# Two-layer relational graph network over 100000 nodes and 50000 edges

A Trainium2 kernel in raw Bass, and a series of changes to it. Each change is traced through the code, then its result is given.

The kernel streams 25 blocks of 4096 node rows, with 32 nodes of 64 features in each of 128 partitions, and later 28 groups of edges. SP moves blocks between DRAM and parity-indexed slots of `arena`. DVE normalises rows, ACT does squares, square roots and PSUM copies, and PE transposes pairs of nodes and multiplies by the weights in eight PSUM banks. The Pool queue gathers and scatters edge rows. Order that an engine's own queue does not give comes from counted semaphores such as `A["g1"]`, `A["xu"]` and `prep`, which each consumer waits for before it reads or reuses a buffer.

## The inputs

The reference program's inputs, by name, type and shape:

~~~text
x: float32 [100000, 64]
src: int32 [50000]
dst: int32 [50000]
edge_attr_64: float32 [50000, 64]
edge_type_32: int32 [50000]
L0_gnn_W1: float32 [64, 128]
L0_gnn_b1: float32 [128]
L0_gnn_W2: float32 [128, 64]
L0_gnn_b2: float32 [64]
L1_gnn_relation_weight: float32 [32, 64, 64]
L1_gnn_res_w1: float32 [64, 64]
L1_gnn_res_w2: float32 [64, 64]
~~~

## The kernel

This version passes the check below. Parts that the changes do not touch are left out, as marked.

~~~python
from contextlib import ExitStack
import concourse.bass as bass
from concourse import mybir
ALU = mybir.AluOpType
ACT = mybir.ActivationFunctionType
AX = mybir.AxisListType
F32 = mybir.dt.float32
F16 = mybir.dt.float16
I32 = mybir.dt.int32
P = 128
N = 100000
E = 50000
D = 64
HID = 128
R = 32
EPS = 1e-5
CB = 32
BROWS = P * CB
NB = -(-N // BROWS)
NPAD = NB * BROWS
KN = NB * CB
BW = CB * D
TAIL_P = (N - (NB - 1) * BROWS) // CB
TAIL_SPLIT = TAIL_P // 16 * 16
KE = 392
EFULL = E // KE
ETAIL = E - EFULL * KE
GT = 14
GE = KE // GT
EPAD = P * KE
ESPLIT = 112
KS = 424
GS = 4
NGS = KS // GS
RW = 2 * D + 2
MW = D + 1
WW = RW + MW
KEY_PAD = 1 << 20
SKIP = 1 << 20
SLOT_SKIP = 1 << 23
ROW_SKIP = 1 << 21
FAR = 1e30
TINY = 1e-30
MM = 512
GW = GT * D
def after(eng, sem, value):
    if isinstance(value, int) and value <= 0:
        return
    eng.wait_ge(sem, value)
def known(value, at_least, below):
    return not isinstance(value, int) or at_least <= value < below
class Order:
    def __init__(self, eng, sem):
        self.eng, self.sem, self.n = eng, sem, 0
    def did(self, ins):
        ins.then_inc(self.sem, 1)
        self.n += 1
    def wait(self):
        self.eng.wait_ge(self.sem, self.n)
    def do(self, ins):
        self.did(ins)
        self.wait()
def build(nc, x, src, dst, eattr, etype, w1, b1, w2, b2, relw, rw1, rw2, out):
    with ExitStack() as ctx:
        def sb(name, shape, dt=F32):
            return ctx.enter_context(nc.sbuf_tensor(name, shape, dt))
        def sem(name):
            return ctx.enter_context(nc.semaphore(name))
        def sem2(name):
            return [sem(name + "_even"), sem(name + "_odd")]
        def sems(prefix, names):
            return {k: sem(f"{prefix}_{k}") for k in names.split()}
        g0_t = nc.dram_tensor("g0_by_node", (NPAD, D), F32).ap()
        g1_t = nc.dram_tensor("g1_by_node", (NPAD, D), F32).ap()
        x1_t = nc.dram_tensor("x1_by_node", (NPAD, D), F32).ap()
        h_t = nc.dram_tensor("h_by_node", (NPAD, D), F32).ap()
        xd_t = nc.dram_tensor("x_of_destination", (EPAD, D), F32).ap()
        g1d_t = nc.dram_tensor("g1_of_destination", (EPAD, D), F32).ap()
        x1d_t = nc.dram_tensor("x1_of_destination", (EPAD, D), F32).ap()
        hd_t = nc.dram_tensor("h_of_destination", (EPAD, D), F32).ap()
        slot_t = nc.dram_tensor("slot_rows", (P * KS, RW), F32).ap()
        edge_t = nc.dram_tensor("edge_rows", (1 + EPAD, MW), F32).ap()
# ... lines 83 to 98 left out
        dinv2_e = sb("dinv2_e", [P, KE])
        tmp_a = sb("tmp_a", [P, KE + 1])
        tmp_b = sb("tmp_b", [P, KE + 1])
        tmp_i = sb("tmp_i", [P, KE], I32)
        tmp_j = sb("tmp_j", [P, KE], I32)
        lo_key = sb("lo_key", [P, KE])
        hi_key = sb("hi_key", [P, KE])
        pos = sb("pos", [P, KE])
        onesk = sb("onesk", [P, KE])
        cnt = sb("cnt", [P, 6, R])
        cnti = sb("cnti", [P, 2, R], I32)
        rel_no = sb("rel_no", [P, R])
        tile_no = sb("tile_no", [1, KS])
        tile_reli = sb("tile_reli", [1, KS], I32)
        w1_sb = sb("w1_sb", [P, HID])
        w2_sb = sb("w2_sb", [P, D])
        b1_sb = sb("b1_sb", [P, 1])
        b2_sb = sb("b2_sb", [P, D])
        res_in = sb("res_in", [P, P])
        res_sb = sb("res_sb", [P, P])
        res1_sb = sb("res1_sb", [P, P])
        stat = sb("stat", [P, 2, 6, CB])
        estat = sb("estat", [P, 6, GT])
        rden = sb("rden", [P, 2, GT])
        smax = sb("smax", [P, 2])
        src_idx = sb("src_idx", [P, 2, GT], I32)
        out_idx = sb("out_idx", [P, 2, GT], I32)
        slot_idx = sb("slot_idx", [P, 2, GS], I32)
        slot_e = sb("slot_e", [P, 2, GS])
        fix_i = sb("fix_i", [P, 1], I32)
        fix_s = sb("fix_s", [P, 12])
        last_i = sb("last_i", [P, 1], I32)
        hsum = sb("hsum", [P, MW])
        fix_sum = sb("fix_sum", [P, MW])
        fix_x = sb("fix_x", [P, D])
        fix_c = sb("fix_c", [P, D])
# ... lines 135 to 137 left out
        fix_h = sb("fix_h", [P, D])
        fix_two = sb("fix_two", [P, P])
        fix_t = sb("fix_t", [P, P])
        fix_hid = sb("fix_hid", [P, P])
# ... lines 142 to 150 left out
        banks = ctx.enter_context(nc.psum_tensor("banks", [P, 8, MM], F32))
        def part(buffer, at, shape, dt=F32):
            n = 1
            for k in shape:
                n *= k
            words = buffer[:, at:at + (n + 1) // 2] if dt == F16 else buffer[:, at:at + n]
            words = words if dt == F32 else words.bitcast(dt)
            if len(shape) == 1:
                return words
            if len(shape) == 2:
                return words.rearrange("p (a b) -> p a b", b=shape[1])
            return words.rearrange("p (a b c) -> p a b c", b=shape[1], c=shape[2])
# ... lines 163 to 166 left out
        ZW = KS * RW // 16
# ... lines 168 to 183 left out
        seen = part(chain, 2 * P, [2 * P])
        def slot(k):
            return arena[:, k * BW:(k + 1) * BW]
        def eslot(k, n=1):
            return ebuf[:, k * GW:(k + n) * GW]
        def cols(ap):
            return ap.rearrange("p (c f) -> p c f", f=D)
        def bank(k, n=1):
            return banks[:, k:k + n, :].rearrange("p a b -> p (a b)")
        def wide(ap, c, f=D):
            return ap.unsqueeze(2).to_broadcast([P, c, f])
        def b2_over(c):
            return b2_sb[:].unsqueeze(1).to_broadcast([P, c, D])
        filled, loaded, consts = sem("filled"), sem("inputs_loaded"), sem("pool_constants")
# ... lines 198 to 203 left out
        A = sems("a", "rows centered square std g turned at h relu u g1 xu x1")
        a_in, a_g0, a_g1, a_x1 = sem2("a_x_loaded"), sem2("a_g0_stored"), sem2("a_g1_stored"), sem2("a_x1_stored")
        B = sems("b", "rows centered square std h turned t o low leaky out")
# ... lines 207 to 229 left out
        ALL = 16 * GT * (GE // 2)
        STORES = [16 * (NB // 2 + 1), 16 * (NB // 2)]
        FIX_1_STEPS = 13
        N_LOADS = 9 + 3 + 9
        block = ctx.enter_context(nc.Block())
        def row_steps(s, n, k):
            return s["steps"] * n + s["first"] + k
# ... lines 237 to 242 left out
        def over_blocks(eng, step):
            step(0, 0, 0)
            step(1, 1, 0)
            with eng.Fori(1, NB // 2) as i:
                step(2 * i, 0, i)
                step(2 * i + 1, 1, i)
            step(NB - 1, 0, NB // 2)
            step(NB, 1, NB // 2)
# ... lines 251 to 272 left out
        def features_in(u, kind):
            u0 = (GE - 1 - ETAIL // GT) // 2
            return 32 * (u + 1) if kind == "none" else 32 * u0 + 48 * (u + 1 - u0)
        def group(table, g):
            return table.rearrange("(p t) f -> p (t f)", p=P)[:, bass.ds(g * GW, GW)]
        def rows(table, b, parts=P, first=0):
            if isinstance(b, int):
                at = b * BROWS + first * CB
                return table[at:at + parts * CB, :].rearrange("(p c) f -> p (c f)", c=CB)
            return table[bass.ds(b * BROWS, BROWS), :].rearrange("(p c) f -> p (c f)", c=CB)
        def move_block(eng, dram, here, b, signal, store):
            parts = [(0, P)]
            if isinstance(b, int) and b == NB - 1 and dram.shape[0] == N:
                parts = [(0, TAIL_SPLIT), (TAIL_SPLIT, TAIL_P)]
            for lo, hi in parts:
                there, mine = rows(dram, b, hi - lo, lo), here[lo:hi, :]
                eng.dma_start(there if store else mine, mine if store else there).then_inc(signal, 16)
        def all_landed(eng, signals, counts):
            for q in range(2):
                eng.wait_ge(signals[q], counts[q] if isinstance(counts, list) else counts)
        @block.sync
        def _(sp):
            count = [0]
            def load(to, of):
                sp.dma_start(to, of).then_inc(loaded, 16)
                count[0] += 1
            def load_edges(tile, vec):
                full = vec[0:EFULL * KE].rearrange("(p t) -> p t", t=KE)
                load(tile[0:ESPLIT, 0:KE], full[0:ESPLIT, :])
                load(tile[ESPLIT:EFULL, 0:KE], full[ESPLIT:EFULL, :])
                load(tile[EFULL:P, 0:ETAIL], vec[EFULL * KE:E].unsqueeze(0))
            sp.wait_ge(filled, 1)
            load_edges(dsti, dst)
            load_edges(tmp_j, etype)
            load_edges(srci, src)
            ctx.enter_context(nc.allow_non_contiguous_dma(reason="one number in each partition"))
            later = dst[KE:EFULL * KE].rearrange("(p t) -> p t", t=KE)
            load(dsti[0:ESPLIT, KE:KE + 1], later[0:ESPLIT, 0:1])
            load(dsti[ESPLIT:EFULL - 1, KE:KE + 1], later[ESPLIT:EFULL - 1, 0:1])
            load(dsti[EFULL - 1:EFULL, KE:KE + 1], dst[EFULL * KE:EFULL * KE + 1].unsqueeze(0))
            load(w1_sb[0:D, :], w1)
            load(w1_sb[D:P, :], w1)
            load(w2_sb[:], w2)
            load(b1_sb[:], b1.unsqueeze(1))
            load(b2_sb[:], b2.partition_broadcast(P))
            load(res_in[0:D, 0:D], rw1)
            load(res_in[D:P, D:P], rw2)
            load(fix_two[0:D, 0:D], rw1)
            load(fix_two[D:P, D:P], rw1)
            assert count[0] == N_LOADS, count[0]
            lanes = slot_t.rearrange("(l s) w -> l (s w)", l=P)
            for k in range(16):
                sp.dma_start(lanes[:, k * ZW:(k + 1) * ZW], zero).then_inc(zeroed, 16)
            pads = edge_t[E + 1:EPAD + 1, :].rearrange("(l s) w -> l (s w)", s=2)
            sp.dma_start(pads, zero[0:(EPAD - E) // 2, 0:2 * MW]).then_inc(zeroed, 16)
            sp.wait_ge(zeroed, 16 * 17)
            def load_a(b, q):
                after(sp, A["x1"], 2 * (b - 1))
                move_block(sp, x, slot(q), b, a_in[q], store=False)
            def step_a(b, q, u):
                if known(b, 0, NB - 1):
                    load_a(b + 1, 1 - q)
                if known(b, 0, NB):
                    sp.wait_ge(A["g"], b + 1)
                    move_block(sp, g0_t, slot(6 + q), b, a_g0[q], store=True)
                if known(b, 1, NB + 1):
                    sp.wait_ge(A["g1"], 4 * b)
                    move_block(sp, g1_t, slot(9 - q), b - 1, a_g1[1 - q], store=True)
                    sp.wait_ge(A["x1"], 2 * b)
                    move_block(sp, x1_t, slot(11 - q), b - 1, a_x1[1 - q], store=True)
            def over_a():
                step_a(0, 0, 0)
                step_a(1, 1, 0)
                with sp.Fori(1, NB // 2 - 1) as i:
                    step_a(2 * i, 0, i)
                    step_a(2 * i + 1, 1, i)
                for b in range(NB - 3, NB + 1):
                    step_a(b, b % 2, b // 2)
            load_a(0, 0)
            over_a()
            all_landed(sp, a_g0, STORES)
            all_landed(sp, a_g1, STORES)
            all_landed(sp, a_x1, STORES)
            all_landed(sp, x_kept, 16 * (GE // 2))
            def load_e1(g, q):
                after(sp, e1["centered"], g - 1)
                sp.dma_start(eslot(q), group(xd_t, g)).then_inc(e1_x[q], 16)
            def load_b(b, q):
                after(sp, B["out"], 4 * (b - 1))
                move_block(sp, x1_t, slot(q), b, b_in[q], store=False)
            def step_e1(g, q, u):
                if known(g, 0, GE - 1):
                    load_e1(g + 1, 1 - q)
                if known(g, 0, NB - 1):
                    load_b(g + 1, 1 - q)
                if known(g, 0, NB):
                    sp.wait_ge(B["h"], g + 1)
                    move_block(sp, h_t, slot(6 + q), g, b_h[q], store=True)
                if known(g, 1, GE + 1):
                    sp.wait_ge(e1["g1"], 2 * g)
                    sp.dma_start(group(g1d_t, g - 1), eslot(8 - q)).then_inc(e1_kept[1 - q], 16)
                if known(g, 1, NB + 1):
                    sp.wait_ge(B["out"], 4 * g)
                    move_block(sp, out, slot(9 - q), g - 1, b_out[1 - q], store=True)
# ... lines 377 to 385 left out
            def load_e2(g, q):
                after(sp, e2["h"], g - 1)
                sp.dma_start(eslot(q), group(xd_t, g)).then_inc(e2_in[q], 16)
                sp.dma_start(eslot(2 + q), group(g1d_t, g)).then_inc(e2_in[q], 16)
# ... lines 390 to 405 left out
            def load_perm(s, q, u, kind):
# ... lines 407 to 411 left out
                for lo, hi in ((0, ESPLIT), (ESPLIT, EFULL)):
                    sp.dma_start(perm_rows[lo:hi, q, :, 0:D], by_edge[lo:hi, bass.ds(g * GT, GT), :]).then_inc(c_ef[q], 16)
                if kind == "whole":
                    sp.dma_start(perm_rows[EFULL:P, q, :, 0:D],
# ... lines 416 to 421 left out
            def load_slots(j, q, u):
                after(sp, rel_sent[q], 16 * GS * u)
                by_lane = slot_t.rearrange("(l s) w -> l s w", l=P)
                sp.dma_start(slot_w[:, q, :, 0:RW], by_lane[:, bass.ds(j * GS, GS), :]).then_inc(rel_in[q], 16)
# ... lines 426 to 437 left out
            def load_f(g, q, u):
                after(sp, f["out"], 4 * (g - 1))
                sp.dma_start(eslot(q), group(hd_t, g)).then_inc(f_in[q], 16)
                sp.dma_start(eslot(2 + q), group(x1d_t, g)).then_inc(f_in[q], 16)
            over_groups(sp, load_f)
        @block.vector
        def _(dve):
            v = nc.vector
            tt, ts, stt = v.tensor_tensor, v.tensor_scalar, v.scalar_tensor_tensor
            def link(ins, signal, n):
                ins.then_inc(signal, 1)
                dve.wait_ge(signal, n)
            o = Order(dve, prep)
# ... lines 451 to 491 left out
               ALU.add).then_inc(deg_read, 1)
            dve.wait_ge(deg_root, 1)
            link(v.reciprocal(dinv, degs[:, 1, :]), dinv_ready, 1)
            def centre(s, n, st, c, xin, xc):
                link(v.tensor_reduce(st[:, 0, :], cols(xin), AX.X, ALU.add), s["rows"], row_steps(s, n, 1))
                link(ts(st[:, 1, :], st[:, 0, :], 1.0 / D, None, ALU.mult), s["rows"], row_steps(s, n, 2))
                tt(cols(xc), cols(xin), wide(st[:, 1, :], c), ALU.subtract).then_inc(s["centered"], 1)
            def deviation(s, n, st, sq):
                dve.wait_ge(s["square"], n + 1)
                link(v.tensor_reduce(st[:, 5, :], cols(sq), AX.X, ALU.add), s["rows"], row_steps(s, n, 3))
                ts(st[:, 2, :], st[:, 5, :], 1.0 / D, EPS, ALU.mult, ALU.add).then_inc(s["rows"], 1)
                dve.wait_ge(s["std"], n + 1)
                link(v.reciprocal(st[:, 4, :], st[:, 3, :]), s["rows"], row_steps(s, n, 5))
            def relu_times(to, xc, factor, c):
                return stt(out=cols(to), in0=cols(xc), scalar=0.0, in1=wide(factor, c), op0=ALU.max, op1=ALU.mult)
            def half_a(b, q, u, z):
                at = slice(z * CB // 2, (z + 1) * CB // 2)
                dve.wait_ge(A["g1"], 4 * b + 2 * z + 2)
                if z == 0:
                    after(dve, a_x1[q], 16 * u)
                x1 = cols(slot(10 + q))[:, at, :]
                link(tt(x1, cols(slot(8 + q))[:, at, :], cols(slot(q))[:, at, :], ALU.add), A["xu"], 2 * b + z + 1)
                tt(x1, x1, b2_over(CB // 2), ALU.add).then_inc(A["x1"], 1)
            def step_a(b, q, u):
                st = stat[:, q]
                if known(b, 0, NB):
                    dve.wait_ge(a_in[q], 16 * (u + 1) + (16 if isinstance(b, int) and b == NB - 1 else 0))
                    centre(A, b, st, CB, slot(q), slot(2 + q))
                if known(b, 1, NB + 1):
                    half_a(b - 1, 1 - q, u - (1 - q), 0)
                if known(b, 0, NB):
                    deviation(A, b, st, slot(4 + q))
                    link(tt(st[:, 5, :], st[:, 4, :], dinv[:, bass.ds(b * CB, CB)], ALU.mult), A["rows"], row_steps(A, b, 6))
                    after(dve, a_g0[q], 16 * u)
                    relu_times(slot(6 + q), slot(2 + q), st[:, 5, :], CB).then_inc(A["g"], 1)
                if known(b, 1, NB + 1):
                    half_a(b - 1, 1 - q, u - (1 - q), 1)
            over_blocks(dve, step_a)
            o.did(tt(same[:, 1:KE], key[:, 1:KE], key[:, 0:KE - 1], ALU.is_equal))
            o.did(ts(head[:], key[:, 0:KE], key[:, 0:1], None, ALU.is_equal))
            o.did(tt(tmp_a[:, 0:KE], key[:, 1:KE + 1], key[:, 0:KE], ALU.is_equal))
            o.did(ts(diag[:], ident[:], key[:, 0:1], None, ALU.mult))
            at_step["first keys"] = o.n
            o.wait()
            o.do(tt(tmp_b[:, 0:KE], tmp_a[:, 0:KE], head[:], ALU.max))
            o.did(stt(out=outi[:], in0=tmp_b[:, 0:KE], scalar=float(SKIP), in1=key[:, 0:KE], op0=ALU.mult, op1=ALU.add))
            o.do(tt(fix_s[:, 0:1], key[:, KE:KE + 1], key[:, 0:1], ALU.is_equal))
            o.did(stt(out=fix_i[:], in0=fix_s[:, 0:1], scalar=float(SKIP), in1=key[:, 0:1], op0=ALU.mult, op1=ALU.add))
            o.did(ts(last_i[:], key[:, KE - 1:KE], float(N - 1), None, ALU.min))
            o.do(v.tensor_tensor_scan(out=tmp_a[:, 0:KE], data0=same[:, 0:KE], data1=onesk[:], initial=0.0,
                                      op0=ALU.mult, op1=ALU.add))
            o.do(v.tensor_copy(fix_s[:, 2:3], tmp_a[:, KE - 1:KE]))
            o.do(ts(tmp_a[:, 0:KE], tmp_a[:, 0:KE], 1.0, None, ALU.add))
            at_step["edge degrees"] = o.n
            o.did(v.tensor_reduce(fix_s[:, 3:4], head[:], AX.X, ALU.add))
            dve.wait_ge(prep_pe, 1)
            o.did(v.tensor_copy(first_row[:], bank(0)[:, 0:P]))
            o.did(v.tensor_copy(res_sb[:], bank(0)[:, P:2 * P]))
            o.did(v.tensor_copy(res1_sb[:], bank(0)[:, 2 * P:3 * P]))
            o.wait()
            o.do(stt(out=carry[:], in0=first_row[:], scalar=key[:, KE - 1:KE], in1=upper[:], op0=ALU.is_equal, op1=ALU.mult))
            at_step["carry"] = o.n
            dve.wait_ge(prep_act, 1)
            o.do(v.reciprocal(dinv_e[:], tmp_b[:, 0:KE]))
            o.do(tt(dinv2_e[:], dinv_e[:], dinv_e[:], ALU.mult))
            dve.wait_ge(prep_pe, 2)
            o.do(tt(fix_s[:, 4:5], bank(0)[:, 0:1], fix_s[:, 3:4], ALU.add))
            o.do(ts(fix_s[:, 5:6], fix_s[:, 4:5], 1.0, None, ALU.add))
            at_step["fix degrees"] = o.n
            dve.wait_ge(prep_act, 2)
            o.do(v.reciprocal(fix_s[:, 7:8], fix_s[:, 6:7]))
            def sum_group(s, g, q, width):
                for k in range(GT):
                    t = g * GT + k
# ... lines 566 to 572 left out
            def clear(n):
                v.memset(rows_e[:, 1, GT - 1, :], 0.0).then_inc(cleared, 1)
                v.memset(hsum[:], 0.0).then_inc(cleared, 1)
                dve.wait_ge(cleared, 2 * n)
# ... lines 577 to 585 left out
            def e1_keep(g, q, u, c):
# ... lines 587 to 591 left out
                tt(cols(eslot(7 + q))[:, 8 * c:8 * c + w, :], cols(bank(6)[:, 0:w * D]),
                   wide(dinv_e[:, bass.ds(g * GT + 8 * c, w)], w), ALU.mult).then_inc(e1["g1"], 1)
            def quad_b(b, q, u, z):
                n = 4 * b + z
# ... lines 596 to 600 left out
                link(tt(leaky, bank(4 + z % 2), low, ALU.max), B["leaky"], n + 1)
                tt(cols(slot(8 + q))[:, at, :], cols(leaky), cols(slot(q))[:, at, :], ALU.add).then_inc(B["out"], 1)
            def step_e1(g, q, u):
                st = stat[:, q]
                if known(g, 0, GE):
                    dve.wait_ge(e1_x[q], 16 * (u + 1))
                    centre(e1, g, estat[:], GT, eslot(q), eslot(2))
                if known(g, 0, NB):
                    dve.wait_ge(b_in[q], 16 * (u + 1))
                    centre(B, g, st, CB, slot(q), slot(2 + q))
                if known(g, 0, GE):
                    deviation(e1, g, estat[:], eslot(3))
                    link(tt(estat[:, 5, :], estat[:, 4, :], dinv2_e[:, bass.ds(g * GT, GT)], ALU.mult), e1["rows"], row_steps(e1, g, 6))
                    relu_times(eslot(4), eslot(2), estat[:, 5, :], GT).then_inc(e1["rows"], 1)
                if known(g, 0, NB):
                    deviation(B, g, st, slot(4 + q))
                    after(dve, b_h[q], 16 * u)
                    relu_times(slot(6 + q), slot(2 + q), st[:, 4, :], CB).then_inc(B["h"], 1)
                if known(g, 0, GE):
                    dve.wait_ge(e1["rows"], row_steps(e1, g, 7))
                    e1_part(g, q, u)
                before = (g - 1, 1 - q, u - (1 - q))
                if known(g, 1, GE + 1):
                    e1_keep(*before, 0)
                if known(g, 1, NB + 1):
                    quad_b(*before, 0)
                    quad_b(*before, 1)
                if known(g, 1, GE + 1):
                    e1_keep(*before, 1)
                if known(g, 1, NB + 1):
                    quad_b(*before, 2)
                    quad_b(*before, 3)
# ... lines 633 to 676 left out
            def place(r, done):
# ... lines 678 to 681 left out
                link(tt(tmp_a[:, 0:KE], tmp_a[:, 0:KE], tmp_b[:, 0:KE], ALU.mult), sort, done + 3)
                tt(pos[:], pos[:], tmp_a[:, 0:KE], ALU.add).then_inc(sort, 1)
            for r in range(GE, R):
                place(r, o.n)
# ... lines 686 to 728 left out
            def step_perm(s, q, u, kind):
# ... lines 730 to 735 left out
                for j in range(GT):
# ... lines 737 to 742 left out
                    stt(out=perm_rows[:, q, k, D + 2:RW], in0=later, scalar=goes_on[:, bass.ds(g * GT + k, 1)],
                        in1=cols(eslot(2))[:, k, :], op0=ALU.mult, op1=ALU.add).then_inc(c["hf"], 1)
            over_perm(dve, step_perm)
            o.did(v.tensor_copy(tile_rel[0:1, 0, :], tile_no[:]))
# ... lines 747 to 811 left out
            def step_f(g, q, u):
# ... lines 813 to 818 left out
                if known(g, 0, GE):
# ... lines 820 to 825 left out
                    two = eslot(4, 2).rearrange("p (k f) -> p k f", f=P)
                    tt(two[:, :, 0:D], cols(eslot(q)), cols(eslot(6)), ALU.add).then_inc(f["plus"], 1)
                    tt(two[:, :, D:P], cols(eslot(q)), cols(eslot(6)), ALU.mult).then_inc(f["times"], 1)
            over_groups(dve, step_f)
            step_f(GE, 0, GE // 2)
# ... lines 831 to 845 left out
        def _(pool):
# ... lines 847 to 853 left out
            def alone():
                pool.sem_inc(waits_over["pool"], 1)
            def scatter(table, idx, of, bound, signal):
                pool.indirect_dma_start(out=table[:, :], out_offset=bass.IndirectOffsetOnAxis(ap=idx, axis=0),
                                        in_=of, in_offset=None, bounds_check=bound,
                                        oob_is_err=False).then_inc(signal, 16)
            def gather(to, table, idx, signal):
                pool.indirect_dma_start(out=to, out_offset=None, in_=table[:, :],
                                        in_offset=bass.IndirectOffsetOnAxis(ap=idx, axis=0)).then_inc(signal, 16)
# ... lines 863 to 871 left out
            def keep_x(g, q, u):
                pool.wait_ge(x_got[q], 16 * GT * (u + 1))
                alone()
                pool.dma_start(group(xd_t, g), eslot(q)).then_inc(x_kept[q], 16)
# ... lines 876 to 891 left out
            def send(table, idx_ready, sent, g, q, of):
                pool.wait_ge(idx_ready, g + 1)
                alone()
                for k in range(GT):
                    scatter(table, out_idx[:, q, k:k + 1], cols(of)[:, k, :], N - 1, sent[q])
            def send_fix(n, table, row):
                pool.wait_ge(fix["ve"], at_step[f"fix {n}"])
                scatter(table, fix_i[:, 0:1], row[:], N - 1, fix["sent"])
            def send_e1(g, q, u):
                pool.wait_ge(e1["g1"], 2 * (g + 1))
                send(g1_t, e1_out, e1_sent, g, q, eslot(7 + q))
            def step_e1(g, q, u):
                get(e1, e1_src, e1_got, g0_t, g, q, u)
                if known(g, 2, GE):
                    send_e1(g - 2, q, u - 1)
# ... lines 907 to 917 left out
            def send_e2(g, q, u):
                pool.wait_ge(e2["h"], g + 1)
                send(h_t, e2_out, e2_sent, g, q, eslot(6 + q))
# ... lines 921 to 964 left out
            def send_f(g, q, u):
                pool.wait_ge(f["out"], 4 * (g + 1))
                send(out, f_out, f_sent, g, q, eslot(7 + q))
# ... lines 968 to 972 left out
        def _(act):
# ... lines 974 to 981 left out
            def root(s, n, st):
                act.wait_ge(s["rows"], row_steps(s, n, 4))
                activation(st[:, 3, :], st[:, 2, :], ACT.Sqrt).then_inc(s["std"], 1)
            def quad_a(b, q, u, z):
                n = 4 * b + z
                act.wait_ge(A["turned"], n + 1)
                after(act, A["h"], n - 1)
                copy(part(chain, z % 2 * MM, [MM]), bank(z % 2)).then_inc(A["at"], 1)
                act.wait_ge(A["h"], n + 1)
                after(act, A["u"], n - 1)
                activation(part(chain, 2 * MM + z % 2 * 2 * MM, [2 * MM]), bank(2 + z % 2 * 2, 2), ACT.Relu,
                           bias=b1_sb[:, 0:1]).then_inc(A["relu"], 1)
                act.wait_ge(A["u"], n + 1)
                if z == 0:
                    after(act, a_g1[q], 16 * u)
                    after(act, A["xu"], 2 * (b - 1))
                copy(slot(8 + q)[:, z * MM:(z + 1) * MM], bank(6 + z % 2)).then_inc(A["g1"], 1)
            def step_a(b, q, u):
                before = (b - 1, 1 - q, u - (1 - q))
                if known(b, 0, NB):
                    square(A, b, slot(2 + q), slot(4 + q))
                if known(b, 1, NB + 1):
                    quad_a(*before, 0)
                    quad_a(*before, 1)
                if known(b, 0, NB):
                    root(A, b, stat[:, q])
                if known(b, 1, NB + 1):
                    quad_a(*before, 2)
                    quad_a(*before, 3)
            over_blocks(act, step_a)
            act.wait_ge(prep, at_step["edge degrees"])
            activation(tmp_b[:, 0:KE], tmp_a[:, 0:KE], ACT.Sqrt).then_inc(prep_act, 1)
            act.wait_ge(prep, at_step["fix degrees"])
            activation(fix_s[:, 6:7], fix_s[:, 5:6], ACT.Sqrt).then_inc(prep_act, 1)
            def index(ring, of, g, q, signal):
                copy(ring[:, q, :], of[:, bass.ds(g * GT, GT)]).then_inc(signal, 1)
# ... lines 1018 to 1040 left out
            def step_e1(g, q, u):
                if known(g, 0, GE - 1):
                    after(act, e1_got[1 - q], 16 * GT * (u + q))
                    index(src_idx, meta[:, :, 0], g + 1, 1 - q, e1_src)
                if known(g, 1, GE + 1):
                    after(act, e1_sent[1 - q], 16 * GT * (u - (1 - q)))
                    index(out_idx, outi, g - 1, 1 - q, e1_out)
                if known(g, 0, GE):
                    square(e1, g, eslot(2), eslot(3))
                if known(g, 0, NB):
                    square(B, g, slot(2 + q), slot(4 + q))
                if known(g, 0, GE):
                    root(e1, g, estat[:])
                if known(g, 0, NB):
                    root(B, g, stat[:, q])
                one, two = known(g, 1, GE + 1), known(g, 1, NB + 1)
                for name, c in (("e_turn", 0), ("b_turn", 0), ("e_relu", 0), ("b_low", 0), ("b_turn", 1), ("e_turn", 1),
                                ("b_low", 1), ("b_turn", 2), ("e_relu", 1), ("b_low", 2), ("b_turn", 3), ("b_low", 3)):
                    if name == "e_turn" and one:
                        e1_turn(g - 1, c)
                    if name == "e_relu" and one:
                        e1_relu(g - 1, c)
                    if name == "b_turn" and two:
                        b_turn(g - 1, c)
                    if name == "b_low" and two:
                        b_low(g - 1, c)
            over_both(act, step_e1)
            act.wait_ge(fix["ve"], at_step["variance 0"])
            activation(fix_s[:, 10:11], fix_s[:, 9:10], ACT.Sqrt).then_inc(fix["act"], 1)
            act.wait_ge(fix["pe"], 2)
            copy(fix_t[0:D, :], bank(1)[0:D, 0:P]).then_inc(fix["act"], 1)
# ... lines 1072 to 1090 left out
            act.wait_ge(fix["ve"], at_step["variance 1"])
            activation(fix_s[:, 10:11], fix_s[:, 9:10], ACT.Sqrt).then_inc(fix["act"], 1)
            all_landed(act, e2_sent, ALL)
            act.wait_ge(sort, at_step["slot rows"])
            def step_perm(s, q, u, kind):
                g = GE - 1 - s
# ... lines 1097 to 1100 left out
            def rel_turn(j, q):
                act.wait_ge(rel["turned"], j + 1)
                after(act, rel["tr"], j - 1)
                copy(slot_ht[:, q], bank(q).rearrange("p (k s) -> p k s", s=P)).then_inc(rel["ht"], 1)
            def rel_tanh(j, q):
                act.wait_ge(rel["z"], j + 1)
                after(act, rel["q"], j - 1)
                activation(slot_th[:, q], slot_z[:, q], ACT.Tanh).then_inc(rel["th"], 1)
# ... lines 1109 to 1115 left out
            act.wait_ge(soft, at_step["exponents"])
            activation(tmp_a[:, 0:KE], tmp_b[:, 0:KE], ACT.Exp).then_inc(soft_exp, 1)
            act.wait_ge(soft_exp, 1)
            all_landed(act, c_sent, ALL)
            edge_rows = arena[:].rearrange("p (t w) -> p t w", w=MW)
            def weigh(g, q):
                after(act, f["head"], GT * (g - 1))
                for k in range(GT):
                    t = g * GT + k
                    activation(rows_g[:, q, k, :], edge_rows[:, bass.ds(t, 1), :].rearrange("p a w -> p (a w)"), ACT.Copy,
                               scale=tmp_a[:, bass.ds(t, 1)]).then_inc(f["weighted"], 1)
            def f_post(g, c):
                n, w = 4 * g + c, min(4, GT - 4 * c) * P
# ... lines 1129 to 1156 left out
        def _(pe):
# ... lines 1158 to 1160 left out
            def count(t, k):
# ... lines 1162 to 1165 left out
                matmul(banks[:, 1, 0:KN // 2], lo_hot[:, k % 4, :], hi_hot[:, k % 4, KN // 2:KN],
                       start=first, stop=last, skip_group_check=True).then_inc(hot_used, 1)
            for k in range(8):
                count(k, k)
# ... lines 1170 to 1174 left out
            def turn_a(b, q, z):
# ... lines 1176 to 1178 left out
                for k in range(4):
                    at = (8 * z + 2 * k) * D
                    ins = transpose(bank(z % 2)[:, k * P:(k + 1) * P], slot(6 + q)[:, at:at + P], ident[:])
                ins.then_inc(A["turned"], 1)
            def hidden(to, at, w):
                matmul(bank(to)[:, 0:w], w1_sb[0:D, :], at[0:D, 0:w], start=True, stop=True)
                return matmul(bank(to + 1)[:, 0:w], w1_sb[D:P, :], at[D:P, 0:w], start=True, stop=True)
            def output(to, hid, tiles):
                for k in range(tiles):
                    at = k % 2 * MM + k // 2 * P
                    ins = matmul(bank(to)[:, k * D:(k + 1) * D], hid[:, at:at + P], w2_sb[:], start=True, stop=True)
                return ins
            def hidden_a(n, z):
                pe.wait_ge(A["at"], n + 1)
                after(pe, A["relu"], n - 1)
                hidden(2 + z % 2 * 2, part(chain, z % 2 * MM, [MM]), MM).then_inc(A["h"], 1)
            def output_a(n, z):
                pe.wait_ge(A["relu"], n + 1)
                after(pe, A["g1"], n - 1)
                output(6 + z % 2, part(chain, 2 * MM + z % 2 * 2 * MM, [2 * MM]), 8).then_inc(A["u"], 1)
            def step_a(b, q, u):
                if known(b, 1, NB + 1):
                    for z in range(4):
                        n = 4 * (b - 1) + z
                        if z == 0:
                            turn_a(b - 1, 1 - q, z)
                        hidden_a(n, z)
                        if z < 3:
                            turn_a(b - 1, 1 - q, z + 1)
                        output_a(n, z)
            over_blocks(pe, step_a)
            pe.wait_ge(prep, at_step["first keys"])
            pe.wait_ge(A["at"], 4 * NB)
            matmul(bank(0)[:, 0:P], ones[:], diag[:], start=True, stop=True)
            transpose(bank(0)[:, P:2 * P], res_in[:], ident[:])
            transpose(bank(0)[:, 2 * P:3 * P], fix_two[:], ident[:]).then_inc(prep_pe, 1)
            pe.wait_ge(prep, at_step["carry"])
            matmul(bank(0)[:, 0:1], carry[:], fix_s[:, 2:3], start=True, stop=True).then_inc(prep_pe, 1)
            pe.wait_ge(prep, at_step["fix degrees"])
            def e1_turn(g, q, c):
# ... lines 1219 to 1221 left out
                for k in range(pairs):
                    at = (8 * c + 2 * k) * D
                    ins = transpose(bank(0)[:, k * P:(k + 1) * P], eslot(5 + q)[:, at:at + P], ident[:])
                ins.then_inc(e1["turned"], 1)
            def e1_hidden(g, c):
                n = 2 * g + c
                pe.wait_ge(e1["at"], n + 1)
                after(pe, e1["relu"], n)
                hidden(2, part(chain, c * MM, [MM]), (4 - c) * P).then_inc(e1["h"], 1)
            def e1_output(g, c):
                n = 2 * g + c
                pe.wait_ge(e1["relu"], n + 1)
                after(pe, e1["g1"], n)
                output(6, part(chain, 2 * MM + c * 2 * MM, [2 * MM]), 8 - 2 * c).then_inc(e1["u"], 1)
            def b_turn(b, q, z):
                n = 4 * b + z
                pe.wait_ge(B["h"], b + 1)
                after(pe, B["t"], n - 1)
                for k in range(4):
                    at = (8 * z + 2 * k) * D
                    ins = transpose(bank((1, 7)[z % 2])[:, k * P:(k + 1) * P], slot(6 + q)[:, at:at + P], ident[:])
                ins.then_inc(B["turned"], 1)
            def b_residual(b, z):
                n = 4 * b + z
                pe.wait_ge(B["t"], n + 1)
                after(pe, B["leaky"], n - 1)
                t = part(arena, 10 * BW + z % 2 * MM, [MM])
                for k in range(4):
                    at = slice(k * P, (k + 1) * P)
                    ins = matmul(bank(4 + z % 2)[:, at], t[:, at], res1_sb[:], start=True, stop=True)
                ins.then_inc(B["o"], 1)
            def step_e1(g, q, u):
                one, two = known(g, 1, GE + 1), known(g, 1, NB + 1)
                for name, k in (("e_turn", 0), ("b_turn", 0), ("e_hidden", 0), ("b_res", 0), ("b_turn", 1), ("e_output", 0),
                                ("e_turn", 1), ("b_res", 1), ("b_turn", 2), ("e_hidden", 1), ("b_res", 2), ("b_turn", 3),
                                ("e_output", 1), ("b_res", 3)):
                    if name == "e_turn" and one:
                        e1_turn(g - 1, 1 - q, k)
                    if name == "e_hidden" and one:
                        e1_hidden(g - 1, k)
                    if name == "e_output" and one:
                        e1_output(g - 1, k)
                    if name == "b_turn" and two:
                        b_turn(g - 1, 1 - q, k)
                    if name == "b_res" and two:
                        b_residual(g - 1, k)
            over_both(pe, step_e1)
            def carried(s, width, n):
                pe.wait_ge(s["run"], KE)
                matmul(bank(0)[:, 0:width], carry[:], rows_e[:, 1, GT - 1, 0:width],
                       start=True, stop=True).then_inc(fix["pe"], 1)
            carried(e1, D, 0)
            pe.wait_ge(fix["ve"], at_step["fix a"])
            transpose(bank(1)[0:D, 0:P], fix_two[:, 0:D], ident[:]).then_inc(fix["pe"], 1)
            pe.wait_ge(fix["act"], 2)
            matmul(bank(2)[:, 0:P], w1_sb[0:D, :], fix_t[0:D, :], start=True, stop=True).then_inc(fix["pe"], 1)
            pe.wait_ge(fix["act"], 3)
            matmul(bank(3)[:, 0:D], fix_hid[:], w2_sb[:], start=True, stop=True).then_inc(fix["pe"], 1)
            pe.wait_ge(sort, at_step["counts"])
            matmul(bank(1)[:, 0:R], ones[:], cnt[:, 0, :], start=True, stop=True)
            matmul(bank(1)[:, R:2 * R], upper[:], cnt[:, 0, :], start=True, stop=True).then_inc(prep_pe, 1)
            carried(e2, D, 1)
            def rel_turn(j, q, u):
                pe.wait_ge(rel_got[q], 16 * GS * (u + 1))
                after(pe, rel["ht"], j - 1)
                for k in range(GS):
                    ins = transpose(bank(q)[:, k * P:(k + 1) * P], slot_w[:, q, k, D + 2:WW - 1], ident[:])
                ins.then_inc(rel["turned"], 1)
            def rel_project(j, q, u):
                number = [pe.value_load(tile_reli[0:1, bass.ds(j * GS + k, 1)], min_val=0, max_val=R - 1)
# ... lines 1292 to 1295 left out
                for k in range(GS):
                    ins = matmul(bank(2 + q)[:, k * P:(k + 1) * P], slot_ht[:, q, k, :],
                                 flat[:, bass.ds(number[k] * P, P)], start=True, stop=True)
                ins.then_inc(rel["tr"], 1)
            pe.wait_ge(sort, at_step["tiles"])
            pe.wait_ge(rel_weights, 32)
# ... lines 1302 to 1309 left out
            for k, d in enumerate((diag[:], diag_max[:, 0, :], diag_max[:, 1, :])):
                ins = matmul(bank(0)[:, k * P:(k + 1) * P], ones[:], d, start=True, stop=True)
            ins.then_inc(soft_pe, 1)
            def f_turn(g, c):
                n = 4 * g + c
                pe.wait_ge(f["times"], g + 1)
                after(pe, f["t"], n - 1)
                for k in range(min(4, GT - 4 * c)):
                    at = (4 * c + k) * P
                    ins = transpose(bank(c % 2)[:, k * P:(k + 1) * P], eslot(4, 2)[:, at:at + P], ident[:])
                ins.then_inc(f["turned"], 1)
            def f_residual(g, c):
                n = 4 * g + c
                pe.wait_ge(f["t"], n + 1)
                after(pe, f["leaky"], n - 1)
                for k in range(min(4, GT - 4 * c)):
                    at = slice(k * P, (k + 1) * P)
                    ins = matmul(bank(2 + c % 2)[:, at], part(chain, c % 2 * MM, [MM])[:, at], res_sb[:], start=True, stop=True)
                ins.then_inc(f["o"], 1)
            def step_f(g, q, u):
                f_turn(g, 0)
# ... lines 1331 to 1337 left out
            pe.wait_ge(fix["ve"], at_step["fix operands"])
            transpose(bank(1)[:, 0:P], fix_two[:], ident[:]).then_inc(fix["pe"], 1)
            pe.wait_ge(fix["act"], 5)
            matmul(bank(3)[:, 0:P], fix_t[:], res_sb[:], start=True, stop=True).then_inc(fix["pe"], 1)
_INS = ["x", "src", "dst", "edge_attr_64", "edge_type_32", "L0_gnn_W1", "L0_gnn_b1", "L0_gnn_W2", "L0_gnn_b2",
        "L1_gnn_relation_weight", "L1_gnn_res_w1", "L1_gnn_res_w2"]
def kernel(**inputs):
# ... lines 1345 to 1350 left out
    for name in _INS:
        a = _np.ascontiguousarray(inputs[name])
        arrays[f"in_{name}"] = a
        args.append(nc.dram_tensor(f"in_{name}", a.shape, _mybir.dt.from_np(a.dtype), kind="ExternalInput").ap())
    args.append(nc.dram_tensor("result", (N, D), F32, kind="ExternalOutput").ap())
# ... lines 1356 to 1358 left out
~~~

## The check

Each version is built for the chip and then run in the instruction-level simulator with its race detector on. The run must end, and the outputs must be finite and agree with the reference within bounds. A version can fail by a data race (a PSUM bank conflict among them), a semaphore race, a deadlock, NaN or inf, wrong values, a read of memory that it has not written, or a refusal by the build. The simulator fills memory that was never written with NaN and refuses most reads of bytes that still belong to an earlier tile.

## Change 1, to the kernel above

~~~diff
--- before.py
+++ after.py
@@ -116,7 +116,7 @@
         b2_sb = sb("b2_sb", [P, D])
         res_in = sb("res_in", [P, P])
         res_sb = sb("res_sb", [P, P])
-        res1_sb = sb("res1_sb", [P, P])
+        res1_sb = sb("res1_sb", [P, D])
         stat = sb("stat", [P, 2, 6, CB])
         estat = sb("estat", [P, 6, GT])
         rden = sb("rden", [P, 2, GT])
@@ -318,7 +318,7 @@
             load(res_in[0:D, 0:D], rw1)
             load(res_in[D:P, D:P], rw2)
             load(fix_two[0:D, 0:D], rw1)
-            load(fix_two[D:P, D:P], rw1)
+            load(fix_two[0:D, D:P], rw1)
             assert count[0] == N_LOADS, count[0]
             lanes = slot_t.rearrange("(l s) w -> l (s w)", l=P)
             for k in range(16):
@@ -327,7 +327,7 @@
             sp.dma_start(pads, zero[0:(EPAD - E) // 2, 0:2 * MW]).then_inc(zeroed, 16)
             sp.wait_ge(zeroed, 16 * 17)
             def load_a(b, q):
-                after(sp, A["x1"], 2 * (b - 1))
+                after(sp, A["x1"], 4 * (b - 1))
                 move_block(sp, x, slot(q), b, a_in[q], store=False)
             def step_a(b, q, u):
                 if known(b, 0, NB - 1):
@@ -338,7 +338,7 @@
                 if known(b, 1, NB + 1):
                     sp.wait_ge(A["g1"], 4 * b)
                     move_block(sp, g1_t, slot(9 - q), b - 1, a_g1[1 - q], store=True)
-                    sp.wait_ge(A["x1"], 2 * b)
+                    sp.wait_ge(A["x1"], 4 * b)
                     move_block(sp, x1_t, slot(11 - q), b - 1, a_x1[1 - q], store=True)
             def over_a():
                 step_a(0, 0, 0)
@@ -504,28 +504,30 @@
                 link(v.reciprocal(st[:, 4, :], st[:, 3, :]), s["rows"], row_steps(s, n, 5))
             def relu_times(to, xc, factor, c):
                 return stt(out=cols(to), in0=cols(xc), scalar=0.0, in1=wide(factor, c), op0=ALU.max, op1=ALU.mult)
-            def half_a(b, q, u, z):
-                at = slice(z * CB // 2, (z + 1) * CB // 2)
-                dve.wait_ge(A["g1"], 4 * b + 2 * z + 2)
+            def quad_a(b, q, u, z):
+                n = 4 * b + z
+                at = slice(8 * z, 8 * z + 8)
+                dve.wait_ge(A["u"], n + 1)
                 if z == 0:
                     after(dve, a_x1[q], 16 * u)
-                x1 = cols(slot(10 + q))[:, at, :]
-                link(tt(x1, cols(slot(8 + q))[:, at, :], cols(slot(q))[:, at, :], ALU.add), A["xu"], 2 * b + z + 1)
-                tt(x1, x1, b2_over(CB // 2), ALU.add).then_inc(A["x1"], 1)
+                link(tt(cols(slot(10 + q))[:, at, :], cols(bank(6 + z % 2)), cols(slot(q))[:, at, :], ALU.add), A["xu"], n + 1)
+                tt(cols(slot(10 + q))[:, at, :], cols(slot(10 + q))[:, at, :], b2_over(8), ALU.add).then_inc(A["x1"], 1)
             def step_a(b, q, u):
                 st = stat[:, q]
                 if known(b, 0, NB):
                     dve.wait_ge(a_in[q], 16 * (u + 1) + (16 if isinstance(b, int) and b == NB - 1 else 0))
                     centre(A, b, st, CB, slot(q), slot(2 + q))
                 if known(b, 1, NB + 1):
-                    half_a(b - 1, 1 - q, u - (1 - q), 0)
+                    quad_a(b - 1, 1 - q, u - (1 - q), 0)
+                    quad_a(b - 1, 1 - q, u - (1 - q), 1)
                 if known(b, 0, NB):
                     deviation(A, b, st, slot(4 + q))
                     link(tt(st[:, 5, :], st[:, 4, :], dinv[:, bass.ds(b * CB, CB)], ALU.mult), A["rows"], row_steps(A, b, 6))
                     after(dve, a_g0[q], 16 * u)
                     relu_times(slot(6 + q), slot(2 + q), st[:, 5, :], CB).then_inc(A["g"], 1)
                 if known(b, 1, NB + 1):
-                    half_a(b - 1, 1 - q, u - (1 - q), 1)
+                    quad_a(b - 1, 1 - q, u - (1 - q), 2)
+                    quad_a(b - 1, 1 - q, u - (1 - q), 3)
             over_blocks(dve, step_a)
             o.did(tt(same[:, 1:KE], key[:, 1:KE], key[:, 0:KE - 1], ALU.is_equal))
             o.did(ts(head[:], key[:, 0:KE], key[:, 0:1], None, ALU.is_equal))
@@ -540,14 +542,14 @@
             o.did(ts(last_i[:], key[:, KE - 1:KE], float(N - 1), None, ALU.min))
             o.do(v.tensor_tensor_scan(out=tmp_a[:, 0:KE], data0=same[:, 0:KE], data1=onesk[:], initial=0.0,
                                       op0=ALU.mult, op1=ALU.add))
-            o.do(v.tensor_copy(fix_s[:, 2:3], tmp_a[:, KE - 1:KE]))
+            o.did(v.tensor_copy(fix_s[:, 2:3], tmp_a[:, KE - 1:KE]))
             o.do(ts(tmp_a[:, 0:KE], tmp_a[:, 0:KE], 1.0, None, ALU.add))
             at_step["edge degrees"] = o.n
             o.did(v.tensor_reduce(fix_s[:, 3:4], head[:], AX.X, ALU.add))
             dve.wait_ge(prep_pe, 1)
             o.did(v.tensor_copy(first_row[:], bank(0)[:, 0:P]))
             o.did(v.tensor_copy(res_sb[:], bank(0)[:, P:2 * P]))
-            o.did(v.tensor_copy(res1_sb[:], bank(0)[:, 2 * P:3 * P]))
+            o.did(v.tensor_copy(res1_sb[:], bank(0)[:, 2 * P:2 * P + D]))
             o.wait()
             o.do(stt(out=carry[:], in0=first_row[:], scalar=key[:, KE - 1:KE], in1=upper[:], op0=ALU.is_equal, op1=ALU.mult))
             at_step["carry"] = o.n
@@ -994,7 +996,6 @@
                 act.wait_ge(A["u"], n + 1)
                 if z == 0:
                     after(act, a_g1[q], 16 * u)
-                    after(act, A["xu"], 2 * (b - 1))
                 copy(slot(8 + q)[:, z * MM:(z + 1) * MM], bank(6 + z % 2)).then_inc(A["g1"], 1)
             def step_a(b, q, u):
                 before = (b - 1, 1 - q, u - (1 - q))
@@ -1195,6 +1196,7 @@
             def output_a(n, z):
                 pe.wait_ge(A["relu"], n + 1)
                 after(pe, A["g1"], n - 1)
+                after(pe, A["xu"], n - 1)
                 output(6 + z % 2, part(chain, 2 * MM + z % 2 * 2 * MM, [2 * MM]), 8).then_inc(A["u"], 1)
             def step_a(b, q, u):
                 if known(b, 1, NB + 1):
@@ -1246,9 +1248,10 @@
                 pe.wait_ge(B["t"], n + 1)
                 after(pe, B["leaky"], n - 1)
                 t = part(arena, 10 * BW + z % 2 * MM, [MM])
-                for k in range(4):
-                    at = slice(k * P, (k + 1) * P)
-                    ins = matmul(bank(4 + z % 2)[:, at], t[:, at], res1_sb[:], start=True, stop=True)
+                for k in range(8):
+                    lo = k % 2 * D
+                    ins = matmul(bank(4 + z % 2)[:, k * D:(k + 1) * D], t[lo:lo + D, k // 2 * P:(k // 2 + 1) * P],
+                                 res1_sb[lo:lo + D, :], start=True, stop=True)
                 ins.then_inc(B["o"], 1)
             def step_e1(g, q, u):
                 one, two = known(g, 1, GE + 1), known(g, 1, NB + 1)
~~~

The change has DVE form x1 by quarter-blocks straight from PSUM, recounts `A["x1"]` and `A["xu"]`, stores `res1_sb` as two stacked 64-column halves, and drops a wait after one `tensor_copy`. Two things are to be checked: whether `bank(6 + z % 2)` is rewritten only after both its readers finish, and whether `tensor_copy` reads `tmp_a[:, KE - 1:KE]` before the in-place add rewrites it.

PE's `output_a(n, z)` writes `bank(6 + z % 2)`, last used by quarter n - 2. It waits for `A["g1"]` and `A["xu"]` at n - 1. ACT's copy and DVE's linked add each give one increment per quarter, so n - 1 covers quarters 0 to n - 2, and the rewrite follows both readers.

The two readers are not ordered against each other. ACT's copy waits for `A["u"]` at n + 1, and DVE's `quad_a` now does the same. In quarter 0 of block 0 one increment releases both; each reads 512 columns of bank 6 on 128 partitions, and neither waits for the other. The Trainium skill's page "PSUM — Partial Sum Buffer" counts a ScalarE read beside a VectorE read of one bank and quadrant as a collision.

With `o.did`, no wait separates the copy's read of `tmp_a[:, KE - 1:KE]` from the in-place add: a second fault. A third is `b_residual`, whose two row halves write one bank unordered. Both come after `over_blocks(dve, step_a)`, so bank 6 is met first.

Verdict: it fails with a data race.

Result: the version failed with a data race.

~~~text
PsumBankConflict: PSUM bank conflict (core 0): Activation READ(banks) and the earlier DVE READ(banks) both use PSUM bank 6, partitions 0-31, and nothing orders them: the earlier instruction is DVE instruction #821 and engine Activation is only synchronized with DVE instructions through #820. Two engines may not access one 2048-byte PSUM bank within the same 32-partition quadrant at the same time, reads included and whether or not their bytes overlap (here partitions 0-127 on DVE and 0-127 on Activation): the bank is one single-ported RAM per partition and the hardware does not arbitrate. On trn2 the NEFF runs to completion and NRT reports TRAINIUM_NC_ERROR_TYPE_PSUM_COLLISION (NRT_EXEC_COMPLETED_WITH_ERR, code 1004), a colliding read can return corrupted data and a colliding Activation or DVE write is mostly dropped; measured for every pairing of a PE write, an Activation read or write and a DVE read or write in one block, clean across quadrants and across banks. Order the two with a semaphore wait, or put them on different banks. (neuron-cc's scheduler fences such pairs, in a pass concourse does not run; Tile serializes the accesses to each PSUM bank.)
[cut]
~~~

## Change 2, to the kernel above

~~~diff
--- before.py
+++ after.py
@@ -116,7 +116,7 @@
         b2_sb = sb("b2_sb", [P, D])
         res_in = sb("res_in", [P, P])
         res_sb = sb("res_sb", [P, P])
-        res1_sb = sb("res1_sb", [P, P])
+        res1_sb = sb("res1_sb", [P, D])
         stat = sb("stat", [P, 2, 6, CB])
         estat = sb("estat", [P, 6, GT])
         rden = sb("rden", [P, 2, GT])
@@ -318,7 +318,7 @@
             load(res_in[0:D, 0:D], rw1)
             load(res_in[D:P, D:P], rw2)
             load(fix_two[0:D, 0:D], rw1)
-            load(fix_two[D:P, D:P], rw1)
+            load(fix_two[0:D, D:P], rw1)
             assert count[0] == N_LOADS, count[0]
             lanes = slot_t.rearrange("(l s) w -> l (s w)", l=P)
             for k in range(16):
@@ -547,7 +547,7 @@
             dve.wait_ge(prep_pe, 1)
             o.did(v.tensor_copy(first_row[:], bank(0)[:, 0:P]))
             o.did(v.tensor_copy(res_sb[:], bank(0)[:, P:2 * P]))
-            o.did(v.tensor_copy(res1_sb[:], bank(0)[:, 2 * P:3 * P]))
+            o.did(v.tensor_copy(res1_sb[:], bank(0)[:, 2 * P:2 * P + D]))
             o.wait()
             o.do(stt(out=carry[:], in0=first_row[:], scalar=key[:, KE - 1:KE], in1=upper[:], op0=ALU.is_equal, op1=ALU.mult))
             at_step["carry"] = o.n
@@ -1246,9 +1246,10 @@
                 pe.wait_ge(B["t"], n + 1)
                 after(pe, B["leaky"], n - 1)
                 t = part(arena, 10 * BW + z % 2 * MM, [MM])
-                for k in range(4):
-                    at = slice(k * P, (k + 1) * P)
-                    ins = matmul(bank(4 + z % 2)[:, at], t[:, at], res1_sb[:], start=True, stop=True)
+                for k in range(8):
+                    lo = k % 2 * D
+                    ins = matmul(bank(4 + z % 2)[:, k * D:(k + 1) * D], t[lo:lo + D, k // 2 * P:(k // 2 + 1) * P],
+                                 res1_sb[lo:lo + D, :], start=True, stop=True)
                 ins.then_inc(B["o"], 1)
             def step_e1(g, q, u):
                 one, two = known(g, 1, GE + 1), known(g, 1, NB + 1)
~~~

The change loads the second `rw1` copy beside the first in `fix_two`, narrows `res1_sb` to D columns, and splits each `b_residual` matmul into two over 64 partitions. Two things are to be checked: whether all of `fix_two` holds defined values when PE transposes it into `bank(0)`, and whether each `b_residual` matmul pairs the right half of `t` with matching `res1_sb` rows and output columns.

Both loads of `rw1` now fill `fix_two[0:D, :]`. The transpose into `bank(0)[:, 2 * P:3 * P]` turns those 64 rows into the first 64 columns, which are the ones copied to `res1_sb`; `fix_two[D:P, :]` becomes the other 64, which are not copied. The kernel above passes with `fix_two[D:P, 0:D]` not loaded, so lines left out fill that block; `fix_two[D:P, D:P]` is taken to be filled with it. Each half of `res1_sb` holds `rw1` transposed.

In `b_residual`, `lo = k % 2 * D` picks the same half of `t` and of `res1_sb`. Pair `k // 2` goes to column `k * D`, which equals 128 * (k // 2) + 64 * (k % 2). The operands match.

The bank decides. `lo` alternates between 0 and 64, so consecutive matmuls are different 64-row tiles of the array, which run concurrently. Both write 64 fp32 columns of `bank(4 + z % 2)` on all 128 partitions, and no wait stands between them. `hidden` also uses both row halves but writes `bank(to)` and `bank(to + 1)`. The Trainium skill's page "PSUM — Partial Sum Buffer" says different row tiles may not access one bank at the same time, so these writes collide.

Verdict: it fails with a data race.

Result: the version failed with a data race.

~~~text
PsumBankConflict: PSUM bank conflict (core 0): PE WRITE(banks) and the earlier PE WRITE(banks) both use PSUM bank 4, partitions 0-31, and nothing orders them: the earlier instruction is PE instruction #2199 and engine PE is only synchronized with PE instructions through #2196. PSUM collision: two Tensor Engine matmuls from different row tiles (stationary operands at SBUF partitions 0 and 64, tiling mode 64x128) write the same PSUM bank quadrant (partitions 0-127 and 0-127) without ordering. The PE array runs different row tiles of one tiling mode concurrently; on trn2 this is NRT error 1004 (PSUM_COLLISION) at 4 or more fp32 columns per matmul and silently wrong sums at 1-2 columns. Order the two with a semaphore wait, or put them on different banks. (neuron-cc's scheduler fences such pairs, in a pass concourse does not run; Tile serializes the accesses to each PSUM bank.)
[cut]
~~~

## Change 3, to the kernel above

~~~diff
--- before.py
+++ after.py
@@ -994,7 +994,6 @@
                 act.wait_ge(A["u"], n + 1)
                 if z == 0:
                     after(act, a_g1[q], 16 * u)
-                    after(act, A["xu"], 2 * (b - 1))
                 copy(slot(8 + q)[:, z * MM:(z + 1) * MM], bank(6 + z % 2)).then_inc(A["g1"], 1)
             def step_a(b, q, u):
                 before = (b - 1, 1 - q, u - (1 - q))
~~~

The change removes ACT's wait on `A["xu"]` before `quad_a` copies a new block's first quarter from PSUM into `slot(8 + q)`. Two things are to be checked: whether both `half_a` reads of the block previously held in `slot(8 + q)` are ordered before that copy, and whether the wait on `a_g1[q]` covers that block's store to `g1_t`.

Block b overwrites block b - 2 in `slot(8 + q)`. In this loop DVE reads that slot only in the first `tt` of `half_a`, and `link` makes DVE wait for its `A["xu"]` increment. For b = 2, both reads of block 0 lie in DVE's `step_a` for block 1, so DVE has seen `A["xu"]` at 2 before it enters `step_a` for block 2. There `deviation` issues the `ts` that brings `A["rows"]` to `row_steps(A, 2, 4)`.

ACT's `root(A, b, stat[:, q])` waits for that value in its own `step_a` for block 2; `quad_a` of block 2 is called in the next step. ACT's queue is a strict FIFO, so the copy stands behind that wait and behind both reads. The same shift holds for every b.

SP stores block b - 2 from this slot with `a_g1` of the block's parity. `g1_t` has NPAD rows, so `move_block` issues one DMA of 16. The store of block b itself waits for `A["g1"]` at 4 * (b + 1), so only u = b // 2 stores can have counted, and `16 * u` means all have landed.

Verdict: it passes the check.

Result: the version passed the check.
